# A change to a kernel

A Trainium2 kernel in Tile for eight cores. Each change is traced through the code before it is run; then its result is given, and at the end why.

## The inputs

From the reference program:

~~~python
kernel_name = 'mk_recurrent_d1_jaxref_r4_7b965c'
~~~

The reference program's inputs, by name, type and shape, before any split over the cores:

~~~text
L0_attn_x: bfloat16 [4, 1024, 256]
L0_attn_time_mix_k: bfloat16 [256]
L0_attn_time_mix_v: bfloat16 [256]
L0_attn_time_mix_r: bfloat16 [256]
L0_attn_time_decay: bfloat16 [256]
L0_attn_time_first: bfloat16 [256]
L0_attn_Wk: bfloat16 [256, 256]
L0_attn_Wv: bfloat16 [256, 256]
L0_attn_Wr: bfloat16 [256, 256]
L0_attn_Wo: bfloat16 [256, 256]
L0_attn_ln_w: bfloat16 [256]
L0_attn_ln_b: bfloat16 [256]
L0_ffn_router_weight: bfloat16 [8, 256]
L0_ffn_correction_bias: bfloat16 [8]
L0_ffn_w_gate: bfloat16 [8, 256, 128]
L0_ffn_w_up: bfloat16 [8, 256, 128]
L0_ffn_w_down: bfloat16 [8, 128, 256]
L0_ffn_sw_gate: bfloat16 [256, 128]
L0_ffn_sw_up: bfloat16 [256, 128]
L0_ffn_sw_down: bfloat16 [128, 256]
~~~

## The kernel

This version passes the check below.

~~~python
import contextlib
import concourse.bass as bass
from concourse import mybir
from concourse.libnrt import PhysicalAddress, get_dma_mask_from_physical, logical_to_physical_core_id
from concourse.masks import make_identity
F32 = mybir.dt.float32
BF = mybir.dt.bfloat16
ALU = mybir.AluOpType
AF = mybir.ActivationFunctionType
AX = mybir.AxisListType
ET = mybir.EngineType
EPS = 1e-5
def input_shard_spec():
    return {"L0_attn_x": (("core_a", "core_b"), "hbm", None)}
def route(arm, rank, src=None):
    base = arm.logical - arm.logical % 8
    phys = lambda r: logical_to_physical_core_id(base + r, arm.node_id_4, trn_type="TRN2")
    pd = phys(rank)
    pa = PhysicalAddress.from_phys(pd, node_id=arm.node_id_4)
    mask = get_dma_mask_from_physical(int(arm) % 128 if src is None else phys(src), pd)
    return dict(pid=pa.pnc, routing_id=pa.rid, dma_engine_mask=mask)
def arrivals(arm, rank, srcs):
    return sum(bin(route(arm, rank, r)["dma_engine_mask"]).count("1") for r in srcs)
def kernel(tc, ins, outs):
    nc = tc.nc
    with contextlib.ExitStack() as st:
        body(tc, nc, ins, outs[0], st)
def body(tc, nc, ins, out, st):
    V, S, P, T, Y = nc.vector, nc.scalar, nc.gpsimd, nc.tensor, nc.sync
    x = ins["L0_attn_x"][:, :, :].flatten_outer_dims()
    cp = st.enter_context(tc.sbuf_pool(name="const", bufs=1))
    wk = st.enter_context(tc.sbuf_pool(name="work", bufs=8))
    pt = st.enter_context(tc.psum_pool(name="pt", bufs=2))
    pm = st.enter_context(tc.psum_pool(name="pm", bufs=4))
    pf = st.enter_context(tc.psum_pool(name="pf", bufs=2))
    dp = st.enter_context(tc.tile_pool(name="dram", bufs=1, space=bass.MemoryType.DRAM))
    st.enter_context(tc.manual_schedule(engines={ET.PE, ET.Activation, ET.DVE, ET.Pool, ET.SP}))
    def sb(shape, name, dt=F32):
        return cp.tile(shape, dt, name=name)
    stp = [sb([128, 1], f"stp{d}") for d in range(2)]
    hal = sb([128, 2], "hal", BF)
    rec = sb([128, 8, 4, 256], "rec", BF)
    P.memset(hal[:], 0.0)
    wn = [sb([128, 2, 256], f"wn{i}", BF) for i in range(4)]
    vec = sb([128, 7, 2], "vec", BF)
    rwn = sb([8, 256], "rwn", BF)
    xt = [sb([128, 2, 256], f"xt{h}", BF) for h in range(2)]
    xj = lambda j: xt[j // 2][:, j % 2, :]
    cb = sb([128, 8], "cb", BF)
    sg, su = sb([128, 2, 128], "sg", BF), sb([128, 2, 128], "su", BF)
    wg, wu = sb([128, 8, 2, 128], "wg", BF), sb([128, 8, 2, 128], "wu", BF)
    sd, wd = sb([128, 256], "sd", BF), sb([128, 8, 256], "wd", BF)
    def ldw(i, nm, q=Y):
        q.dma_start(out=wn[i][:], in_=ins["L0_attn_" + nm][:, :].rearrange("(p k) c -> p k c", k=2))
    def ldv(i, nm, q=Y):
        q.dma_start(out=vec[:, i, :], in_=ins["L0_attn_" + nm][:].rearrange("(p k) -> p k", k=2))
    for j in range(4):
        Y.dma_start(out=xj(j), in_=x[128 * j:128 * j + 128, :])
    Y.dma_start(out=rwn[:], in_=ins["L0_ffn_router_weight"][:, :])
    ldw(0, "Wk")
    ldv(0, "time_mix_k")
    ldv(1, "ln_w")
    ldv(2, "ln_b")
    ldw(2, "Wr")
    Y.dma_start(out=cb[:], in_=ins["L0_ffn_correction_bias"][:].unsqueeze(0).broadcast_to([128, 8]))
    ldv(3, "time_mix_r")
    def ldgu(w, nm, lo, hi):
        Y.dma_start(out=w[:, lo:hi], in_=ins["L0_ffn_" + nm][lo:hi, :, :].rearrange("e (p k) i -> p e k i", k=2))
    ldgu(wg, "w_gate", 0, 8)
    ldgu(wu, "w_up", 0, 4)
    Y.dma_start(out=sg[:], in_=ins["L0_ffn_sw_gate"][:, :].rearrange("(p k) i -> p k i", k=2))
    Y.dma_start(out=su[:], in_=ins["L0_ffn_sw_up"][:, :].rearrange("(p k) i -> p k i", k=2))
    junk = sb([128, 512], "junk", BF)
    V.memset(junk[:], 0.0)
    ident = sb([128, 128], "ident", BF)
    make_identity(nc, ident[:])
    ones = sb([128, 128], "ones", BF)
    P.memset(ones[:], 1.0)
    mhalf = sb([128, 4], "mhalf")
    P.memset(mhalf[:], -0.5)
    ldv(4, "time_mix_v", P)
    ldv(5, "time_decay", P)
    ldv(6, "time_first", P)
    ldw(1, "Wv", P)
    ldw(3, "Wo", P)
    cc = st.enter_context(tc.collective(replica_groups=[list(range(8))], shared_outs=[stp[0][:], stp[1][:], hal[:], rec[:]], sems=8))
    even = nc.vector.partition_id() % 2 == 0
    dmy = sb([128, 1], "dmy")
    S.activation(dmy[:], junk[:, 0:1], AF.Sqrt)
    warm = pm.tile([128, 512], F32, name="mm")
    def heat(n):
        for _ in range(n):
            T.matmul(warm[:], junk[:, 0:128], junk[:], start=True, stop=True)
    vf = sb([128, 2, 2], "vf")
    mx = [sb([128, 2, 2], f"mx{i}") for i in range(3)]
    mxv = sb([128, 2], "mxv")
    ww = {i: sb([128, 2, 2, 256], f"ww{i}", BF) for i in (0, 2)}
    wv = sb([128, 2, 256], "wv", BF)
    wo = sb([128, 2, 256], "wo", BF)
    vslot = {0: 0, 2: 3}
    def wT(i, ps):
        for k in range(2):
            for r in range(2):
                T.transpose(ps[:, k, r * 128:(r + 1) * 128], wn[i][:, r, k::2], ident[:])
    def wev(i, ps, ks, ws=(0, 1)):
        for k in ks:
            for w in ws:
                S.activation(ww[i][:, w, k, :], ps[:, k, :], AF.Identity, scale=mx[i][:, w, k:k + 1])
    def mixv(i):
        V.tensor_copy(mx[i][:, 0, :], vec[:, vslot[i], :])
        V.tensor_scalar(mx[i][:, 1, :], vec[:, vslot[i], :], -1.0, 1.0, ALU.mult, ALU.add)
    bst = sb([128, 4, 6], "bst")
    mv = sb([128, 4, 2], "mv")
    va = sb([128, 4], "va")
    rs = sb([128, 2, 4], "rs")
    xn = sb([128, 4, 256], "xn", BF)
    xr = sb([128, 4, 256], "xr", BF)
    xT = sb([128, 2, 512], "xT", BF)
    rwT = sb([128, 2, 8], "rwT", BF)
    heat(5)
    rps = pf.tile([128, 2, 8], BF, name="ffn")
    xps_ = []
    for h in range(2):
        xps = pt.tile([128, 2, 256], BF, name="tp")
        for j in range(2):
            for k in range(2):
                T.transpose(xps[:, k, j * 128:(j + 1) * 128], xj(2 * h + j)[:, k::2], ident[:])
        xps_.append(xps)
    S.copy(xT[:, :, 0:256], xps_[0][:])
    for k in range(2):
        T.transpose(rps[:, k, :], rwn[:, k::2], ident[0:8, 0:8])
    heat(2)
    rs1, rs2 = rs[:, 0, :], rs[:, 1, :]
    def xr_(j, eng=V):
        eng.tensor_scalar(xr[:, j, :], xj(j), mv[:, j, 0:1], rs2[:, j:j + 1], ALU.subtract, ALU.mult)
    def xn_(j):
        V.tensor_scalar(xn[:, j, :], xj(j), mv[:, j, 0:1], rs1[:, j:j + 1], ALU.subtract, ALU.mult)
    def var2(hs):
        V.tensor_scalar(va[:, hs], mv[:, hs, 1], 1.0 + EPS, EPS * EPS, ALU.mult, ALU.add)
        S.activation(va[:, hs], va[:, hs], AF.Sqrt)
    lo, hi2 = slice(0, 2), slice(2, 4)
    V.bn_stats(bst[:, 0, :], xj(0))
    V.bn_stats(bst[:, 1, :], xj(1))
    V.bn_aggr(mv[:, 0, :], bst[:, 0, :])
    V.bn_stats(bst[:, 2, :], xj(2))
    V.bn_aggr(mv[:, 1, :], bst[:, 1, :])
    V.bn_stats(bst[:, 3, :], xj(3))
    var2(lo)
    S.copy(xT[:, :, 256:512], xps_[1][:])
    V.bn_aggr(mv[:, 2, :], bst[:, 2, :])
    V.tensor_copy(rwT[:], rps[:])
    V.bn_aggr(mv[:, 3, :], bst[:, 3, :])
    V.reciprocal(rs2[:, lo], va[:, lo])
    var2(hi2)
    S.activation(dmy[:], junk[:, 0:1], AF.Silu)
    xr_(0)
    xr_(1)
    V.reciprocal(rs2[:, hi2], va[:, hi2])
    mixv(0)
    xr_(2)
    xr_(3)
    P.tensor_copy(vf[:], vec[:, 1:3, :])
    P.tensor_scalar(rs1[:], mv[:, :, 1], EPS, None, ALU.add)
    P.tensor_tensor(rs1[:], rs1[:], mhalf[:], ALU.pow)
    lg = pf.tile([128, 5, 8], F32, name="ffn")
    wkv = pt.tile([128, 4, 256], BF, name="tp")
    wps, vps = wkv[:, 0:2, :], wkv[:, 2:4, :]
    wT(0, wps)
    for k in range(2):
        T.matmul(lg[:, 4, :], ones[:], rwT[:, k, :], start=(k == 0), stop=(k == 1))
    for j in range(4):
        for k in range(2):
            T.matmul(lg[:, j, :], xT[:, k, j * 128:(j + 1) * 128], rwT[:, k, :], start=(k == 0), stop=(k == 1))
    wT(1, vps)
    rws, l1, sc, sfc = sb([128, 8], "rws"), sb([128, 4, 8], "l1"), sb([128, 4, 8], "sc"), sb([128, 4, 8], "sfc")
    l1r = sb([128, 4, 8], "l1r")
    bc_e = lambda ap: ap.unsqueeze(2).broadcast_to([128, 4, 8])
    bc_j = lambda ap: ap.unsqueeze(1).broadcast_to([128, 4, 8])
    V.tensor_scalar(ww[0][:, 0, 0, :], wps[:, 0, :], mx[0][:, 0, 0:1], None, ALU.mult)
    wev(0, wps, [0], [1])
    V.tensor_copy(rws[:], lg[:, 4, :])
    hc = sb([128, 2], "hc", BF)
    aT = sb([128, 2, 512], "aT", BF)
    nT = sb([128, 2, 512], "nT", BF)
    arp = [pm.tile([128, 512], BF, name="mm") for k in range(2)]
    wro = pt.tile([128, 4, 256], BF, name="tp")
    rps_r, ops = wro[:, 0:2, :], wro[:, 2:4, :]
    for j in range(4):
        for k in range(2):
            T.transpose(arp[k][:, j * 128:(j + 1) * 128], xr[:, j, k::2], ident[:])
        T.transpose(ops[:, j // 2, j % 2 * 128:(j % 2 + 1) * 128], wn[3][:, j % 2, j // 2::2], ident[:])
    wT(2, rps_r)
    for k in range(2):
        V.tensor_scalar(aT[:, k, :], arp[k][:], vf[:, 0, k:k + 1], vf[:, 1, k:k + 1], ALU.mult, ALU.add)
    wev(0, wps, [1])
    V.tensor_tensor(l1[:], bc_j(rws[:]), bc_e(mv[:, :, 0]), ALU.mult)
    V.tensor_copy(hc[:], aT[:, :, 511])
    V.tensor_tensor(l1[:], lg[:, 0:4, :], l1[:], ALU.subtract)
    mixv(2)
    V.scalar_tensor_tensor(l1[:], l1[:], 1e-20, bc_e(rs1), ALU.add, ALU.mult)
    S.activation(sc[:], l1[:], AF.Silu)
    decay, first = sb([128, 2], "decay"), sb([128, 2], "first")
    tv, sl, sln = sb([128, 2, 2], "tv"), sb([128, 2, 2], "sl"), sb([128, 2, 2], "sln")
    xn_(0)
    V.reciprocal(l1r[:], l1[:])
    xn_(1)
    df = [sb([128, 512], f"df{k}", BF) for k in range(2)]
    xv_ = [sb([128, 512], f"xv{k}", BF) for k in range(2)]
    def diff(k):
        P.tensor_tensor(df[k][:, 1:512], aT[:, k, 1:512], aT[:, k, 0:511], ALU.subtract)
    diff(0)
    for arm in tc.SwitchCoreId([ET.Pool], n=512):
        r = arm.logical % 8
        if r % 2 == 0:
            cc.remote_dma(hal[:], hc[:], remote_sem=cc.sems[0], local_sem=cc.sems[7], **route(arm, r + 1))
        else:
            cc.wait_inc(cc.sems[0], arrivals(arm, r, [r - 1]), acquire=[hal[:]])
    P.tensor_copy(mxv[:], vec[:, 4, :])
    P.memset(wu[0:1, 4, 0, 0:1], 0.0)
    ldgu(wu, "w_up", 4, 8)
    diff(1)
    for k in range(2):
        P.tensor_tensor(df[k][:, 0:1], aT[:, k, 0:1], hal[:, k:k + 1], ALU.subtract)
    P.memset(wd[0:1, 0, 0:1], 0.0)
    Y.dma_start(out=wd[:], in_=ins["L0_ffn_w_down"][:, :, :].rearrange("e i h -> i e h"))
    Y.dma_start(out=sd[:], in_=ins["L0_ffn_sw_down"][:, :])
    P.tensor_scalar(df[1][:], df[1][:], mxv[:, 1:2], None, ALU.mult)
    wev(2, rps_r, [0])
    wev(2, rps_r, [1])
    def kr_main(i, pss, ks=(0, 1)):
        for k in ks:
            for d, ps in enumerate(pss):
                dd = slice(d * 128, (d + 1) * 128)
                T.matmul(ps[:], ww[i][:, 0, k, dd], aT[:, k, :], start=(k == 0), stop=False, skip_group_check=True)
                T.matmul(ps[:, 1:512], ww[i][:, 1, k, dd], aT[:, k, 0:511], start=False, stop=False, skip_group_check=True)
    def kr_halo(i, pss):
        for d, ps in enumerate(pss):
            for k in range(2):
                T.matmul(ps[:, 0:1], ww[i][:, 1, k, d * 128:(d + 1) * 128], hal[:, k:k + 1], start=False, stop=(k == 1), skip_group_check=True)
    Kp = [pm.tile([128, 512], F32, name="mm") for d in range(2)]
    kr_main(0, Kp)
    hhs = {}
    def gu(j, u, mid=None, evac=None):
        tsl = slice(j * 128, (j + 1) * 128)
        es = [8] if u == 2 else range(4 * u, 4 * u + 4)
        n = len(es)
        gp = pm.tile([128, 4, 128], F32, name="mm")
        up = pm.tile([128, 4, 128], F32, name="mm") if u < 2 else gp[:, 1:2, :]
        for dst, w, ws in ((gp, wg, sg), (up, wu, su)):
            if mid is not None and dst is up:
                mid()
            for q, e in enumerate(es):
                for k in range(2):
                    lw = ws[:, k, :] if e == 8 else w[:, e, k, :]
                    T.matmul(dst[:, q, :], lw, nT[:, k, tsl], start=(k == 0), stop=(k == 1))
        a = wk.tile([128, 4, 128], BF, name="a")
        S.activation(a[:, 0:n, :], gp[:, 0:n, :], AF.Silu)
        hh = wk.tile([128, 4, 128], BF, name="hh" if u < 2 else "hs")
        hhs[j, u] = hh
        if evac is not None:
            us = wk.tile([128, 4, 128], BF, name="us")
            S.copy(us[:], up[:])
            return lambda: evac.tensor_tensor(hh[:], a[:], us[:], ALU.mult)
        return lambda: V.tensor_tensor(hh[:, 0:n, :], a[:, 0:n, :], up[:, 0:n, :], ALU.mult)
    def cmul(j, u, eng):
        hcb = wk.tile([128, 4, 128], BF, name="hcb")
        eng.tensor_tensor(hcb[:], hhs[j, u][:], cB[:, j, 4 * u:4 * u + 4, :], ALU.mult)
        hhs[j, u] = hcb
    ffns = {}
    def down(j):
        ffns[j] = pf.tile([128, 256], F32, name="ffn")
        for e in [8] + list(range(8)):
            hh = hhs[j, 2] if e == 8 else hhs[j, e // 4]
            T.matmul(ffns[j][:], hh[:, 0 if e == 8 else e % 4, :], sd[:] if e == 8 else wd[:, e, :], start=e == 8, stop=e == 7)
    Kb = sb([128, 2, 512], "Kb", BF)
    Rb, RV = sb([128, 2, 512], "Rb", BF), sb([128, 2, 512], "RV", BF)
    SS, zz = sb([128, 2, 512], "SS", BF), sb([128, 2, 512], "zz", BF)
    hi, sm = sb([128, 8, 2], "hi"), sb([128, 8, 2], "sm")
    gs, g2, gm = sb([128, 8], "gs"), sb([128, 8], "g2"), sb([128, 4, 2], "gm")
    mk, m8, mr = sb([128, 4, 8], "mk"), sb([128, 4, 8], "m8"), sb([128, 4, 8], "mr")
    e0, dn, comb = sb([128, 4, 8], "e0"), sb([128, 4], "dn"), sb([128, 4, 8], "comb", BF)
    V.tensor_tensor(sc[:], sc[:], l1r[:], ALU.mult)
    xn_(2)
    V.tensor_tensor(sfc[:], sc[:], bc_j(cb[:]), ALU.add)
    s4 = sfc[:].rearrange("p j (g q t) -> p (j g) q t", g=2, q=2)
    xn_(3)
    V.tensor_scalar(tv[:], vec[:, 5:7, :], 1e-20, None, ALU.add)
    S.activation(sl[:], tv[:], AF.Silu)
    S.activation(sln[:], tv[:], AF.Silu, scale=-1.0)
    S.copy(wv[:], vps)
    Rp = [pm.tile([128, 512], F32, name="mm") for d in range(2)]
    kr_main(2, Rp, [0])
    kr_halo(0, Kp)
    for d in range(2):
        S.copy(Kb[:, d, :], Kp[d][:])
    nps = pf.tile([128, 2, 512], BF, name="ffn")
    for k in range(2):
        for j in range(4):
            T.transpose(nps[:, k, j * 128:(j + 1) * 128], xn[:, j, k::2], ident[:])
    S.activation(df[0][:], df[0][:], AF.Identity, scale=mxv[:, 0:1])
    for k in (1, 0):
        P.tensor_tensor(xv_[k][:, 1:512], df[k][:, 1:512], aT[:, k, 0:511], ALU.add)
        P.tensor_tensor(xv_[k][:, 0:1], df[k][:, 0:1], hal[:, k:k + 1], ALU.add)
    kr_main(2, Rp, [1])
    kr_halo(2, Rp)
    for d in range(2):
        S.activation(Rb[:, d, :], Rp[d][:], AF.Tanh, scale=0.5)
    V.tensor_tensor(hi[:], s4[:, :, :, 0], s4[:, :, :, 1], ALU.max)
    V.tensor_tensor(sm[:], s4[:, :, :, 0], s4[:, :, :, 1], ALU.add)
    V.tensor_tensor(gs[:], hi[:, :, 0], hi[:, :, 1], ALU.add)
    V.tensor_tensor(g2[:], sm[:, :, 0], sm[:, :, 1], ALU.max)
    V.tensor_tensor(gs[:], gs[:], g2[:], ALU.max)
    gsv = gs[:].rearrange("p (j g) -> p j g", g=2)
    V.tensor_tensor(gm[:, :, 0], gsv[:, :, 0], gsv[:, :, 1], ALU.is_ge)
    V.tensor_tensor(gm[:, :, 1], gsv[:, :, 0], gsv[:, :, 1], ALU.is_lt)
    V.tensor_tensor(mk[:].rearrange("p j (g q) -> p (j g) q", g=2), sfc[:].rearrange("p j (g q) -> p (j g) q", g=2),
                    gm[:].rearrange("p j g -> p (j g)").unsqueeze(2).broadcast_to([128, 8, 4]), ALU.mult)
    V.tensor_copy(nT[:, 0, :], nps[:, 0, :])
    for j in range(4):
        V.max(m8[:, j, :], mk[:, j, :])
    V.tensor_copy(nT[:, 1, :], nps[:, 1, :])
    V.memset(m8[:, :, 2:8], 1e30)
    V.reciprocal(decay[:], tv[:, 0, :])
    V.reciprocal(first[:], sln[:, 1, :])
    for j in range(4):
        V.match_replace(out=mr[:, j, :], in_to_replace=m8[:, j, :], in_values=mk[:, j, :], imm_value=-1e30)
    V.tensor_tensor(decay[:], sl[:, 0, :], decay[:], ALU.mult)
    V.scalar_tensor_tensor(first[:], sl[:, 1, :], -1.0, first[:], ALU.mult, ALU.mult)
    V.scalar_tensor_tensor(e0[:], mr[:], -1e30, sc[:], ALU.is_equal, ALU.mult)
    V.tensor_reduce(dn[:], e0[:], AX.X, ALU.add)
    V.tensor_scalar(dn[:], dn[:], 1e-20, None, ALU.add)
    V.reciprocal(dn[:], dn[:])
    V.tensor_tensor(comb[:], e0[:], bc_e(dn[:]), ALU.mult)
    hh00 = gu(0, 0, evac=V)
    cps = pt.tile([8, 512], BF, name="tp")
    cT = sb([8, 512], "cT", BF)
    def comb_T():
        for j in range(4):
            T.transpose(cps[:, j * 128:(j + 1) * 128], comb[:, j, :], ident[:])
        S.copy(cT[:], cps[:])
    hh01 = gu(0, 1, comb_T, P)
    cd = dp.tile([4, 8, 128], BF, name="cd")
    Y.dma_start(out=cd[:].rearrange("j e t -> e j t"), in_=cT[:].rearrange("e (j t) -> e j t", j=4))
    cB = sb([128, 4, 8, 128], "cB", BF)
    for j in range(4):
        Y.dma_start(out=cB[:, j, :, :], in_=cd[j:j + 1, :, :].broadcast_to([128, 8, 128]))
    hh02 = gu(0, 2)
    se = [sb([128, 1], f"se{d}") for d in range(2)]
    def scan(d, init, lo=0, hi=512):
        V.tensor_tensor_scan(SS[:, d, lo:hi], decay[:, d:d + 1].broadcast_to([128, hi - lo]), Kb[:, d, lo:hi], init, ALU.mult, ALU.add)
    with tc.If(even):
        scan(0, 0.0)
        V.tensor_copy(se[0][:], SS[:, 0, 511:512])
    hh00()
    for d in range(2):
        for arm in tc.SwitchCoreId([ET.Pool], n=512):
            r = arm.logical % 8
            if r % 2 == 0:
                cc.remote_dma(stp[d][:], se[d][:], remote_sem=cc.sems[1 + d], local_sem=cc.sems[7], **route(arm, r + 1))
            else:
                cc.wait_inc(cc.sems[1 + d], arrivals(arm, r, [r - 1]), acquire=[stp[d][:]])
        if d == 0:
            hh01()
            with tc.If(even) as branch:
                scan(1, 0.0)
                V.tensor_copy(se[1][:], SS[:, 1, 511:512])
            with branch.Else():
                scan(0, stp[0][:])
    hh02()
    V.tensor_scalar(Rb[:], Rb[:], 0.5, 0.5, ALU.mult, ALU.add)
    hh10 = gu(1, 0)
    Vp = [pf.tile([128, 512], F32, name="ffn") for d in range(2)]
    for k in (1, 0):
        for d, ps in enumerate(Vp):
            T.matmul(ps[:], wv[:, k, d * 128:(d + 1) * 128], xv_[k][:], start=(k == 1), stop=(k == 0))
    for d in range(2):
        S.copy(RV[:, d, :], Vp[d][:])
    P.tensor_tensor(RV[:, 0, :], Rb[:, 0, :], RV[:, 0, :], ALU.mult)
    P.tensor_tensor(RV[:, 1, :], Rb[:, 1, :], RV[:, 1, :], ALU.mult)
    cmul(0, 0, P)
    hh10()
    with tc.If(even == 0):
        scan(1, stp[1][:], 0, 256)
    hh11 = gu(1, 1)
    def first_S(d):
        S.activation(zz[:, d, :], SS[:, d, :], AF.Identity, scale=first[:, d:d + 1])
    first_S(0)
    hh11()
    gu(1, 2)()
    cmul(0, 1, V)
    with tc.If(even == 0):
        scan(1, SS[:, 1, 255:256], 256)
    cmul(1, 0, P)
    cmul(1, 1, P)
    hh20 = gu(2, 0)
    hh20()
    V.tensor_tensor(zz[:, 0, :], zz[:, 0, :], Kb[:, 0, :], ALU.add)
    first_S(1)
    V.tensor_tensor(zz[:, 1, :], zz[:, 1, :], Kb[:, 1, :], ALU.add)
    for d in range(2):
        V.tensor_tensor(zz[:, d, :], zz[:, d, :], RV[:, d, :], ALU.mult)
    gu(2, 1)()
    gu(2, 2)()
    S.copy(wo[:].rearrange("d r (p k) -> d r k p", k=2), ops.rearrange("d r (k p) -> d r k p", k=2))
    ss = {}
    def ypsum(j):
        y = pt.tile([128, 256], F32, name="tp")
        for d in range(2):
            T.matmul(y[:], zz[:, d, j * 128:(j + 1) * 128], wo[:, d, :], start=(d == 0), stop=(d == 1))
        return y
    def yadd(j, y):
        ss[j] = wk.tile([128, 256], BF, name="s")
        V.tensor_tensor(ss[j][:], y[:], xn[:, j, :], ALU.add)
    def ymat(j):
        yadd(j, ypsum(j))
    gs_ = {}
    def down_g(j):
        down(j)
        gs_[j] = wk.tile([128, 256], BF, name="g")
        S.activation(gs_[j][:], ffns[j][:], AF.Silu)
    def fin(j):
        V.tensor_tensor(ss[j][:], ss[j][:], gs_[j][:], ALU.mult)
        V.tensor_tensor(rec[:, 0, j, :], ss[j][:], xj(j), ALU.add)
    def send(j, cs=slice(0, 256), n=1):
        for arm in tc.SwitchCoreId([ET.Pool], n=512):
            r = arm.logical % 8
            if r:
                cc.remote_dma(rec[:, r, j, cs], rec[:, 0, j, cs], remote_sem=cc.sems[3 + j], local_sem=cc.sems[7], **route(arm, 0))
            elif n:
                cc.wait_inc(cc.sems[3 + j], n * arrivals(arm, 0, range(1, 8)), acquire=[rec[:, 1:8, j, :]])
    ov = out[:, :, :].flatten_outer_dims().rearrange("(r j p) c -> p r j c", r=8, j=4)
    pid_s = nc.sync.partition_id()
    def store(j, r0=0, r1=8):
        Y.dma_start(out=ov[:, r0:r1, j, :], in_=rec[:, r0:r1, j, :], cond=(pid_s == 0))
    def tail(j):
        fin(j)
        send(j)
        store(j, 0, 1)
        store(j, 1, 8)
    down_g(0)
    cmul(2, 0, P)
    hh30 = gu(3, 0, lambda: ymat(0))
    tail(0)
    cmul(2, 1, P)
    hh30()
    down_g(1)
    ymat(1)
    tail(1)
    cmul(3, 0, P)
    gu(3, 1)()
    ymat(2)
    def down_h(j):
        gs_[j] = []
        for h in range(2):
            hs = slice(h * 128, (h + 1) * 128)
            fh = pf.tile([128, 128], F32, name="ffn")
            for n, e in enumerate(list(range(8)) + [8]):
                hh = hhs[j, 2] if e == 8 else hhs[j, e // 4]
                T.matmul(fh[:], hh[:, 0 if e == 8 else e % 4, :], sd[:, hs] if e == 8 else wd[:, e, hs], start=n == 0, stop=n == 8)
            g = wk.tile([128, 128], BF, name="gh")
            S.activation(g[:], fh[:], AF.Silu)
            gs_[j].append(g)
    def tail_h(j, mid=None):
        for h, g in enumerate(gs_[j]):
            hs = slice(h * 128, (h + 1) * 128)
            if mid is not None and h == 1:
                mid[1]()
            V.tensor_tensor(ss[j][:, hs], ss[j][:, hs], g[:], ALU.mult)
            if mid is not None and h == 0:
                mid[0]()
            V.tensor_tensor(rec[:, 0, j, hs], ss[j][:, hs], xj(j)[:, hs], ALU.add)
            send(j, hs, 2 * h)
    down_h(2)
    hh32 = gu(3, 2)
    y3 = ypsum(3)
    tail_h(2, [lambda: cmul(3, 1, V), hh32])
    yadd(3, y3)
    store(2, 0, 1)
    down_h(3)
    tail_h(3)
    store(2, 1, 8)
    store(3, 0, 1)
    store(3, 1, 8)
    for arm in tc.SwitchCoreId([ET.Pool], n=512):
        r = arm.logical % 8
        n = 6 * arrivals(arm, 0, [r]) if r else 0
        if r % 2 == 0:
            n += 3 * arrivals(arm, r + 1, [r])
        cc.wait_inc(cc.sems[7], n, acquire_for_writing=[rec[:, 0, :, :], hc[:], se[0][:], se[1][:]], block_collective=True)
~~~

## The check

Each version is built for the chip and then run in the instruction-level simulator with its race detector on. The run must end, and the outputs must be finite and agree with the reference within bounds. A version can fail by a data race, a semaphore race, a deadlock, NaN or inf, wrong values, a read of memory that it has not written, or a refusal by the build. The simulator fills memory that was never written with NaN and refuses most reads of bytes that still belong to an earlier tile. Tile gives a tile its slot at its first write; tiles of one tag take their slots in the order in which the code first writes them, while other ready work may be reordered; a deadlock over slots is found when the kernel is built. The race detector takes semaphore waits and drains, with what follows from them, as order. Queue order serves between TensorE's matmuls and transposes, except in the row-tile case below; on another engine it does not order a compute instruction's write after an earlier compute instruction's read, whatever the distance. It also counts as data races, when nothing orders them, two engines on one PSUM bank and 32-partition quadrant, reads included; two matmuls from different row tiles of one tiling mode into one bank and quadrant; and two Pool instructions in which different Q7 cores both read or both write the same 16 partitions, the cores being counted from each operand's start partition. A wait on an engine's compute instruction covers its earlier compute instructions. Most reads of SBUF or PSUM bytes last written under another tensor's name are refused, padding included.

## Change 1, to the kernel above

~~~diff
--- before.py
+++ after.py
@@ -72,6 +72,8 @@
     Y.dma_start(out=su[:], in_=ins["L0_ffn_sw_up"][:, :].rearrange("(p k) i -> p k i", k=2))
     junk = sb([128, 512], "junk", BF)
     V.memset(junk[:], 0.0)
+    e0 = sb([128, 4, 9], "e0")
+    V.memset(e0[:, :, 8:9], 1e-20)
     ident = sb([128, 128], "ident", BF)
     make_identity(nc, ident[:])
     ones = sb([128, 128], "ones", BF)
@@ -129,7 +131,7 @@
     S.copy(xT[:, :, 0:256], xps_[0][:])
     for k in range(2):
         T.transpose(rps[:, k, :], rwn[:, k::2], ident[0:8, 0:8])
-    heat(2)
+    heat(1)
     rs1, rs2 = rs[:, 0, :], rs[:, 1, :]
     def xr_(j, eng=V):
         eng.tensor_scalar(xr[:, j, :], xj(j), mv[:, j, 0:1], rs2[:, j:j + 1], ALU.subtract, ALU.mult)
@@ -171,7 +173,6 @@
     for j in range(4):
         for k in range(2):
             T.matmul(lg[:, j, :], xT[:, k, j * 128:(j + 1) * 128], rwT[:, k, :], start=(k == 0), stop=(k == 1))
-    wT(1, vps)
     rws, l1, sc, sfc = sb([128, 8], "rws"), sb([128, 4, 8], "l1"), sb([128, 4, 8], "sc"), sb([128, 4, 8], "sfc")
     l1r = sb([128, 4, 8], "l1r")
     bc_e = lambda ap: ap.unsqueeze(2).broadcast_to([128, 4, 8])
@@ -188,6 +189,9 @@
     for j in range(4):
         for k in range(2):
             T.transpose(arp[k][:, j * 128:(j + 1) * 128], xr[:, j, k::2], ident[:])
+        if j == 1:
+            wT(1, vps)
+    for j in range(4):
         T.transpose(ops[:, j // 2, j % 2 * 128:(j % 2 + 1) * 128], wn[3][:, j % 2, j // 2::2], ident[:])
     wT(2, rps_r)
     for k in range(2):
@@ -201,9 +205,9 @@
     S.activation(sc[:], l1[:], AF.Silu)
     decay, first = sb([128, 2], "decay"), sb([128, 2], "first")
     tv, sl, sln = sb([128, 2, 2], "tv"), sb([128, 2, 2], "sl"), sb([128, 2, 2], "sln")
+    mixv(2)
+    V.reciprocal(l1r[:], l1[:])
     xn_(0)
-    V.reciprocal(l1r[:], l1[:])
-    xn_(1)
     df = [sb([128, 512], f"df{k}", BF) for k in range(2)]
     xv_ = [sb([128, 512], f"xv{k}", BF) for k in range(2)]
     def diff(k):
@@ -278,11 +282,14 @@
     hi, sm = sb([128, 8, 2], "hi"), sb([128, 8, 2], "sm")
     gs, g2, gm = sb([128, 8], "gs"), sb([128, 8], "g2"), sb([128, 4, 2], "gm")
     mk, m8, mr = sb([128, 4, 8], "mk"), sb([128, 4, 8], "m8"), sb([128, 4, 8], "mr")
-    e0, dn, comb = sb([128, 4, 8], "e0"), sb([128, 4], "dn"), sb([128, 4, 8], "comb", BF)
+    dn, comb = sb([128, 4], "dn"), sb([128, 4, 8], "comb", BF)
     V.tensor_tensor(sc[:], sc[:], l1r[:], ALU.mult)
-    xn_(2)
+    xn_(1)
     V.tensor_tensor(sfc[:], sc[:], bc_j(cb[:]), ALU.add)
     s4 = sfc[:].rearrange("p j (g q t) -> p (j g) q t", g=2, q=2)
+    xn_(2)
+    V.tensor_tensor(hi[:], s4[:, :, :, 0], s4[:, :, :, 1], ALU.max)
+    V.tensor_tensor(sm[:], s4[:, :, :, 0], s4[:, :, :, 1], ALU.add)
     xn_(3)
     V.tensor_scalar(tv[:], vec[:, 5:7, :], 1e-20, None, ALU.add)
     S.activation(sl[:], tv[:], AF.Silu)
@@ -305,8 +312,6 @@
     kr_halo(2, Rp)
     for d in range(2):
         S.activation(Rb[:, d, :], Rp[d][:], AF.Tanh, scale=0.5)
-    V.tensor_tensor(hi[:], s4[:, :, :, 0], s4[:, :, :, 1], ALU.max)
-    V.tensor_tensor(sm[:], s4[:, :, :, 0], s4[:, :, :, 1], ALU.add)
     V.tensor_tensor(gs[:], hi[:, :, 0], hi[:, :, 1], ALU.add)
     V.tensor_tensor(g2[:], sm[:, :, 0], sm[:, :, 1], ALU.max)
     V.tensor_tensor(gs[:], gs[:], g2[:], ALU.max)
@@ -326,11 +331,10 @@
         V.match_replace(out=mr[:, j, :], in_to_replace=m8[:, j, :], in_values=mk[:, j, :], imm_value=-1e30)
     V.tensor_tensor(decay[:], sl[:, 0, :], decay[:], ALU.mult)
     V.scalar_tensor_tensor(first[:], sl[:, 1, :], -1.0, first[:], ALU.mult, ALU.mult)
-    V.scalar_tensor_tensor(e0[:], mr[:], -1e30, sc[:], ALU.is_equal, ALU.mult)
+    V.scalar_tensor_tensor(e0[:, :, 0:8], mr[:], -1e30, sc[:], ALU.is_equal, ALU.mult)
     V.tensor_reduce(dn[:], e0[:], AX.X, ALU.add)
-    V.tensor_scalar(dn[:], dn[:], 1e-20, None, ALU.add)
     V.reciprocal(dn[:], dn[:])
-    V.tensor_tensor(comb[:], e0[:], bc_e(dn[:]), ALU.mult)
+    V.tensor_tensor(comb[:], e0[:, :, 0:8], bc_e(dn[:]), ALU.mult)
     hh00 = gu(0, 0, evac=V)
     cps = pt.tile([8, 512], BF, name="tp")
     cT = sb([8, 512], "cT", BF)
~~~

### Trace

1. The hunks in order.
   - (a) `e0 = sb([128, 4, 9], "e0")` is created early, with a Vector memset of column 8 to 1e-20.
   - (b) `heat(2)` becomes `heat(1)`, on tile `warm`, tag mm.
   - (c) `wT(1, vps)` leaves its place after the `lg` matmuls.
   - (d) `wT(1, vps)` reappears after the `arp` transposes of j = 1; the `ops` transposes get a loop of their own. Tiles `wkv` and `wro`, tag tp, and `arp`, tag mm.
   - (e) A `mixv(2)` is added after the `sc` Silu; the `l1r` reciprocal goes ahead of `xn_(0)`; `xn_(1)` leaves.
   - (f) The old `e0` is dropped; `xn_(1)`, `xn_(2)`, `hi` and `sm` are re-placed among the `sfc` lines.
   - (g) The old `hi`/`sm` lines are removed.
   - (h) `e0[:, :, 0:8]` is written and read, the reduce takes all nine columns, and the separate `dn + 1e-20` goes.

2. Hunk (a) with (h): is every byte of `e0` that the reduce reads written first, under that name? The memset writes elements 8, 17, 26 and 35 of each partition's 36 floats. `V.scalar_tensor_tensor(e0[:, :, 0:8], mr[:], -1e30, sc[:], ...)` writes 0..7, 9..16, 18..25 and 27..34. Together that is all 36. `V.tensor_reduce(dn[:], e0[:], AX.X, ALU.add)` folds [128, 4, 9] to [128, 4], the shape of `dn`. Only one tile is now named "e0", since the later one is deleted, and no line between the two places uses the Python name `e0` otherwise.

3. Legality of the same. The output has a row step of 9 floats, innermost step 1 and counts 4 and 8; `mr` and `sc` have counts 4 and 8. Start addresses stay multiples of 4 and every operand starts at partition 0. All are fp32 in SBUF, so no PSUM write rule enters. Does a strided destination upset anything in the Vector engine? A two-source instruction needs no even outermost dimension, and the Trainium skill's Vector page has its baseline mode accept any stride. The memset of value 1e-20 is a normal fp32 number. Growth is 16 bytes per partition before padding, so a space sum adds nothing.

4. The value: old `dn` was (sum of eight) + 1e-20, the new one is the sum of nine with 1e-20 as the last term. `e0` holds `sc` where `mr` equals -1e30, otherwise zero. `sc` is silu(l1) times 1/l1, which is a sigmoid, so the sum is positive and 1e-20 vanishes in rounding. `comb` reads `e0[:, :, 0:8]` against `bc_e(dn[:])`, [128, 4, 8] each, so column 8 cannot leak into `comb`. Same numbers.

5. Same-engine read after write: memset, then the stt, then the reduce, then `comb`. The Trainium skill's Vector page warns that the pipeline drain does not make such a read safe without a semaphore. These are all plain tile accesses outside a critical section, so the dependency tracking sees the read of `e0` after both writes and places the waits. The disjoint columns of the two writes cannot corrupt each other either.

6. Hunk (b): `warm` is written by `heat(5)` and now by one more matmul, each start and stop. No line reads it. No semaphore is hand-counted there. Tag mm first writes remain `warm`, `arp[0]`, `arp[1]`, `Kp[0]`, and so on.

7. Hunks (c) and (d), bank level. `wkv` is [128, 4, 256] bf16, 4 × 256 × 2 = 2048 bytes, one bank, with `wps` = rows 0..1 and `vps` = rows 2..3. Formerly TensorE filled both halves before any reader. Now the code order is: `wT(0, wps)`; Vector reads `wps[:, 0, :]` into `ww[0]`; ScalarE `wev(0, wps, [0], [1])`; TensorE `wT(1, vps)`; ScalarE `wev(0, wps, [1])`. Can TensorE write the bank while Vector or ScalarE reads it? The columns differ but the bank and quadrants are shared, which counts as a collision. Dependencies are kept at bank level within a tensor: `wT(1)` waits for both earlier reads, and `wev(0, wps, [1])` waits for `wT(1)`. Both edges point forward in code order, so the suspicion closes.

8. Do those new waits form a cycle? TensorE stream: `wT(0)`, `lg` matmuls, `arp` transposes for j = 0 and 1, `wT(1)`, `arp` j = 2 and 3, `ops` ×4, `wT(2)`. `wT(1)` needs Vector's `ww[0]` line, which needs `mixv(0)` and `wT(0)`, and ScalarE's `wev`, which needs the same. Ahead of those, Vector runs `xr_(0..3)` and ScalarE runs the Sqrt, copy and Silu lines; none needs anything TensorE does after `wT(1)`. Vector's `aT` lines need all of `arp` but stand after its `ww[0]` read. There is no cycle.

9. Does a transpose into `vps` harm `wps`? The Trainium skill says that a 2-byte transpose clears the bank's bits and overwrites its own words, leaving other data. Nothing accumulates in `wkv`. Each `wT` run is 128 bf16, even and unit step, so pairs are aligned. The data of `wps[:, 1, :]` survive for `wev(0, wps, [1])`.

10. Indices and slots in (d). The second loop runs j = 0..3: `ops[:, 0, 0:128]`, `ops[:, 0, 128:256]`, `ops[:, 1, 0:128]`, `ops[:, 1, 128:256]`, as before. `wro` is first written later, yet still after `wkv` in tag tp: xps0, xps1, `wkv`, `wro`, `cps`. With two slots, `wro` takes the slot of xps1, whose last reader `S.copy(xT[:, :, 256:512], xps_[1][:])` precedes. `cps` still follows `S.copy(wv[:], vps)`, which in turn still follows `wT(1)`. `wT(2, rps_r)` shares a bank with `ops`, TensorE only.

11. Hunk (e): is `mixv(2)` now executed twice? The call before the `1e-20` stt is not removed, so yes. Both write `mx[2]` from `vec[:, 3, :]`, which no one rewrites. The consumers `wev(2, rps_r, [0])` and `[1]` come after the second call, so they depend on it. There is no reader between the two, and the repeated write is tracked on the same engine. It is redundant work with identical bytes.

12. `V.reciprocal(l1r[:], l1[:])` moves before `xn_(0)`; `l1` is complete and `sc` Silu only reads it. `xn_` reads `mv`, `rs1` and `xj`, all written earlier.

13. Hunks (f) and (g): `hi` and `sm` tiles are created above their first use; `s4` views `sfc`, written by the line before `s4`. `xn_(0)`, (1), (2) and (3) each occur once and all precede the `nps` transposes. `gs` and `g2` read `hi` and `sm` later, each now written exactly once. No PSUM is touched, and no cross-engine wait gets a reversed producer.

14. Collective semaphores, the `SwitchCoreId` blocks and the final count on `cc.sems[7]` are untouched; moved Vector work is not inside any branch.

15. Weighing: the riskiest new access is `wT(1, vps)` into a bank that Vector and ScalarE are reading, closed by bank-level ordering whose edges all run forward. The nine-column reduce is closed by `V.memset(e0[:, :, 8:9], 1e-20)`. The doubled `mixv(2)` only repeats equal values. No fault remains; the forecast is a pass.

Verdict before the run: it passes the check (chance of passing: 92 in 100).

### Result

The version passed the check.

## Why change 1 passed

A near version produced NaN or inf:

~~~text
concourse.bass_interp.WorkerFailure: Worker process crashed during simulation: 1 (exit code 1), 2 (exit code 1), 3 (exit code 1), 4 (exit code 1), 5 (exit code 1), 7 (exit code 1), 8 (exit code 1)
Worker 1 raised bass_rust.NonfiniteError: ffn_885 has 16384 nan elements, 25%
(The other workers' errors are in this exception's `raised`, and on stderr.)
~~~

From that version to this one:

~~~diff
--- before.py
+++ after.py
@@ -289,4 +289,7 @@
     s4 = sfc[:].rearrange("p j (g q t) -> p (j g) q t", g=2, q=2)
     xn_(2)
+    V.tensor_tensor(hi[:], s4[:, :, :, 0], s4[:, :, :, 1], ALU.max)
+    V.tensor_tensor(sm[:], s4[:, :, :, 0], s4[:, :, :, 1], ALU.add)
+    xn_(3)
     V.tensor_scalar(tv[:], vec[:, 5:7, :], 1e-20, None, ALU.add)
     S.activation(sl[:], tv[:], AF.Silu)
@@ -310,7 +313,4 @@
     for d in range(2):
         S.activation(Rb[:, d, :], Rp[d][:], AF.Tanh, scale=0.5)
-    V.tensor_tensor(hi[:], s4[:, :, :, 0], s4[:, :, :, 1], ALU.max)
-    V.tensor_tensor(sm[:], s4[:, :, :, 0], s4[:, :, :, 1], ALU.add)
-    xn_(3)
     V.tensor_tensor(gs[:], hi[:, :, 0], hi[:, :, 1], ALU.add)
     V.tensor_tensor(g2[:], sm[:, :, 0], sm[:, :, 1], ALU.max)
~~~

The easiest break was the Vector reshuffle, not the PSUM one. The `nps` transposes read `xn[:, j, k::2]` for all four `j`, and Tile derives dependencies from the code order, so every `xn_` call must stand above them. Here `xn_(0)` to `xn_(3)` do, with `xn_(3)` right after the moved `hi` and `sm` lines and before `T.transpose(nps[:, k, j * 128:(j + 1) * 128], xn[:, j, k::2], ident[:])`.

The near version had `xn_(3)` below the `Rb` Tanh lines, after those transposes. They then read `xn[:, 3, :]` unwritten, which the simulator holds as NaN. Its message, "ffn_885 has 16384 nan elements, 25%", fits: `nps` has the name `ffn`; one half `nps[:, 0, :]` is 128 × 512 = 65536 elements, and block j = 3 is 128 × 128 = 16384, a quarter. The message does not name the instruction; likely it is `V.tensor_copy(nT[:, 0, :], nps[:, 0, :])`.

The rule comes from the check's text on unwritten memory and from the code order. Elsewhere, `wT(1, vps)` shares a bank with the `wps` readers and is serialised by bank-level dependencies, and the memset of column 8 completes `e0` before the reduce.

On a chip. No chip run of this version is shown, and a pass in the simulator leaves that open.

The trace in hindsight. The forecast was right. Step 13 decided it: it notes that all four `xn_` calls occur once and precede the `nps` transposes, exactly what the near version lacked, though step 15 ranks the `wT(1, vps)` bank sharing as the riskiest access instead. The recounts hold: 36 floats of `e0` per partition, 16 bytes of growth, 2048 bytes for `wkv`, and the tp order xps0, xps1, `wkv`, `wro`, `cps`. The pass settles, for the check, the doubts about the split of `wT`, the doubled `mixv(2)` and the nine-column reduce. No step rested on left-out lines.

To carry over. When a change re-places the per-block writes of a tile among other work, check that every block's write still stands in the code before the first instruction that reads the whole tile, such as a transpose loop.
